# A change to a kernel

A Trainium2 kernel in raw Bass. Each change is traced through the code before it is run; then its result is given, and at the end why.

## The inputs

From the reference program:

~~~python
kernel_name = 'mk_audio_tower_d1_tok_audfeat1024_r4_93ba7c'
~~~

The reference program's inputs, by name, type and shape:

~~~text
x: float32 [32, 375, 256]
L0_tok_conv_w: float32 [256, 256, 2]
L0_tok_conv_b: float32 [256]
L0_tok_ln_gamma: float32 [256]
L0_tok_ln_beta: float32 [256]
L0_attn_W_q: float32 [256, 256]
L0_attn_W_k: float32 [256, 256]
L0_attn_W_v: float32 [256, 256]
L0_attn_W_o: float32 [256, 256]
L0_attn_W_down_kv: float32 [256, 64]
L0_attn_W_up_k: float32 [64, 256]
L0_attn_W_up_v: float32 [64, 256]
L0_ffn_gate_w: float32 [16, 256]
L0_ffn_Wg: float32 [16, 1024, 256]
L0_ffn_Wu: float32 [16, 1024, 256]
L0_ffn_Wd: float32 [16, 256, 1024]
L0_ffn_Sg: float32 [512, 256]
L0_ffn_Su: float32 [512, 256]
L0_ffn_Sd: float32 [256, 512]
~~~

## The kernel

This version passes the check below. Parts that the changes do not touch are left out, as marked.

~~~python
import numpy as np
import concourse.bass as bass
from concourse import mybir
from contextlib import ExitStack
F32, F16, I32 = mybir.dt.float32, mybir.dt.float16, mybir.dt.int32
ALU = mybir.AluOpType
ACT = mybir.ActivationFunctionType
AX = mybir.AxisListType
B, S, D = 32, 188, 256
HT = S // 2
TILES = 2 * B
T = B * S
NH, HD = 16, 16
E, CAP = 16, 2 * T // 16
FF, SF = 4 * D, 2 * D
DL = 64
ROW = D + E
WSCALE = 64.0
HSCALE = 4.0
EPS = 1e-5
RING = 4
CG = 4
CH = T // 8
NJ = CH // HT
SLOT_A, SLOT_B = 24, 32
# ... lines 26 to 31 stand in the diff
CW = 3 * 128
HS = CW // 2
TAIL = S - 128
C_ID, C_ONES, C_LOW, C_DECAY = 0, 128, 256, 384
C_TOK = C_DECAY + 3 * S
C_BIT = C_TOK + 64
# ... lines 38 to 40 left out
C_ALL = C_EPS64 + 1
W_CONV, W_Q, W_K, W_V, W_O = 0, 1024, 1536, 2048, 2560
W_GATE = 3072
W_SG = W_GATE + 2 * E
W_SU, W_SD = W_SG + 2 * SF, W_SG + 4 * SF
W_ALL = W_SD + 4 * D
class Chain:
    def __init__(self, eng, sem):
        self.eng, self.sem, self.base, self.n = eng, sem, 0, 0
    def link(self, ins):
        self.mark(ins)
        self.wait()
    def mark(self, ins):
        ins.then_inc(self.sem, 1)
        self.n += 1
    def wait(self):
        self.eng.wait_ge(self.sem, self.base + self.n)
    def enter(self, i, per):
        self.start, self.per, self.n = self.base + self.n, per, 0
        self.base = self.start + i * per
    def leave(self, trips):
        assert self.n == self.per, (self.n, self.per)
        self.base, self.n = self.start + trips * self.per, 0
def build(nc, x_t, conv_w, conv_b, gamma, beta, wq, wk_t, wv_t, wo, w_down, w_up_k, w_up_v, gate, s_g, s_u, s_d,
          e_g, e_u, e_d, const, select, blank, value_rows, out):
    xtab = nc.dram_tensor("token_table", (T, ROW), F32)
    sctab = nc.dram_tensor("score_table", (E, T), F32)
# ... lines 68 to 71 left out
    with ctx:
        def sb(name, shape, dt=F32):
            return ctx.enter_context(nc.sbuf_tensor(name, shape, dt))
        def sem(name):
            return ctx.enter_context(nc.semaphore(name))
        PSUM = ctx.enter_context(nc.psum_tensor("psum", [128, 8 * 512], F32))
        bank = [PSUM[:, 512 * i:512 * (i + 1)] for i in range(8)]
        C = sb("constants", [128, C_ALL])
        ident = C[:, C_ID:C_ID + 128]
        H = sb("hidden", [128, TILES, D])
        MV = sb("mean_var", [128, TILES, 2])
        RSTD = sb("rstd", [128, TILES, 1])
        WH = sb("weights_hi", [128, W_ALL], F16)
        WL = sb("weights_lo", [128, W_ALL], F16)
        ARENA = sb("arena", [128, 25000])
        class Place:
            def __init__(self, at=0):
                self.at = at
            def __call__(self, cols, dt=F32):
                words = cols if dt in (F32, I32) else (cols + 1) // 2
                v = ARENA[:, self.at:self.at + words]
                self.at += words
                assert self.at <= 25000, self.at
                return v if dt == F32 else v.bitcast(dt)
# ... lines 96 to 114 left out
        at2.at = W_ALL
# ... lines 116 to 128 left out
        OTH, OTL = at2(2 * S, F16), at2(2 * S, F16)
        AGGR2 = at2(4)
        STAT2 = [at2(6) for _ in range(2)]
        at2.at = max(at2.at, at0.at)
# ... lines 133 to 165 stand in the diff
        WEH = [HW[:, i * 3072:(i + 1) * 3072].bitcast(F16) for i in range(2)]
        WEL = [HW[:, 6144 + i * 3072:6144 + (i + 1) * 3072].bitcast(F16) for i in range(2)]
        EO = [HW[:, 12288 + i * 1536:12288 + (i + 1) * 1536] for i in range(2)]
        at6 = Place()
# ... lines 170 to 178 left out
        met = {}
        def meet(eng):
            eng.drain().then_inc(engines_met, 1)
            met[id(eng)] = met.get(id(eng), 0) + 5
            eng.wait_ge(engines_met, met[id(eng)])
# ... lines 184 to 193 left out
        def split3(hi_a, lo_a, hi_b, lo_b):
            return ((hi_a, hi_b), (lo_a, hi_b), (hi_a, lo_b))
# ... lines 196 to 209 left out
        WBK = bank[4:6]
# ... lines 211 to 228 left out
        def conv_groups(eng, body):
            body(0, 0, 0)
            body(1, 1, 1)
            with eng.Fori(1, B // 4 - 1) as i:
                body(2 * i, 0, 2)
                body(2 * i + 1, 1, 2)
            body(B // 2 - 2, 0, 3)
# ... lines 236 to 250 stand in the diff
        idx_done, ones_ready = sem("idx_done"), sem("ones_ready")
        w_in = [sem(f"w_in{i}") for i in range(3)]
        wh_ready = [sem(f"wh_ready{i}") for i in range(3)]
        wl_ready = [sem(f"wl_ready{i}") for i in range(3)]
        idx_ready, xg_in, xg_set = sem("idx_ready"), [sem("xg_in0"), sem("xg_in1")], sem("xg_set")
        xgt_done, xgh_ready, xgl_ready = sem("xgt_done"), sem("xgh_ready"), sem("xgl_ready+2")
# ... lines 257 to 269 stand in the diff
                body(2 * i + 1, 1, False, False)
                body(2 * i + 2, 0, False, False)
            body(E - 1, 1, False, True)
# ... lines 273 to 280 stand in the diff
        @block.sync
        def _(sp):
            sp.dma_start(C[:, :], const).then_inc(const_in, 16)
# ... lines 284 to 288 left out
            for dst, src in ((BIAS, conv_b), (GAM, gamma), (BET, beta)):
                sp.dma_start(dst, src.rearrange("(a n) -> a n", a=1).broadcast_to((128, D))).then_inc(bias_in, 16)
# ... lines 291 to 294 left out
            sp.dma_start(WS[:, W_GATE:W_SG].rearrange("p (c n) -> p c n", c=2), gate.rearrange("(c p) n -> p c n", p=128)).then_inc(weights_in, 16)
# ... lines 296 to 331 left out
            def spread_halves(b, par):
# ... lines 333 to 356 left out
                if valid(c):
# ... lines 358 to 362 left out
                    for g in range(4):
                        sp.dma_start(RD[64 * (g % 2):64 * (g % 2) + 64, g // 2 * S:(g // 2 + 1) * S],
                                     heads[g].unsqueeze(1).broadcast_to((4, HD, S))).then_inc(rd_in, 16)
# ... lines 366 to 392 stand in the diff
                sp.dma_start(WST[:, i * 2048:(i + 1) * 2048], src[e, :, :]).then_inc(w_in[i], 16)
            for i in range(3):
                load(0, i)
            with sp.Fori(1, E) as e:
# ... lines 397 to 402 left out
        def _(pool):
# ... lines 404 to 440 left out
            def divide(c):
                if valid(c):
                    pool.wait_ge(od_in, 32 * c + 32)
                    pool.wait_ge(rd_in, 64 * c + 64)
                    nc.gpsimd.tensor_tensor(ON, OD, RD, ALU.mult).then_inc(on_ready, 1)
# ... lines 446 to 449 left out
            def batch(b, par):
# ... lines 451 to 455 left out
                low(KS2[:, 2 * S:4 * S], KF, KS2[:, 0:2 * S], kh_ready, b + 3, kl_ready)
# ... lines 457 to 474 stand in the diff
                nc.gpsimd.memset(XG[par], 0.0).then_inc(xg_set, 1)
            pool.wait_ge(xg_set, 2)
            def list_slots(place, e, par, count):
                nc.gpsimd.tensor_copy(place[par], IDX[:, e, :]).then_inc(idx_ready, 1)
                pool.wait_ge(idx_ready, count)
                hold(pool)
            def gather(par, m):
                n = slot_rows(m)
                nc.gpsimd.indirect_dma_start(
                    XG[par][0:n, m * ROW:(m + 1) * ROW], None, xtab[:, :],
                    bass.IndirectOffsetOnAxis(ap=IDXG[par][0:n, m:m + 1], axis=0)).then_inc(xg_in[par], 16)
# ... lines 486 to 520 left out
        def _(act):
            def copy(dst, src, scale=1.0):
                return nc.scalar.activation(dst, src, ACT.Copy, scale=scale)
# ... lines 524 to 582 left out
            def values(c, par):
                if not valid(c):
                    return
                act.wait_ge(vf_ready, c + 1)
                if isinstance(c, int) and c < 2:
                    act.wait_ge(blanks_in, 16 * 9)
                at_least(act, weighed, 4 * c - 4)
                for t, p0, n, q0, at, h2 in ((0, 0, 128, 0, 0, 0), (1, 64, 64, 0, 0, 1), (2, 0, 64, 64, 0, 1), (1, 0, TAIL, 0, D, 0), (2, 64, TAIL, 0, D, 1)):
                    src = VF[q0:q0 + n, at:at + D].rearrange("p (a h d) -> p a h d", h=2, d=HD)[:, :, h2, :]
                    dst = V[par][p0:p0 + n, :].rearrange("p (t a w) -> p t a w", t=3, w=32)[:, t, :, 0:HD]
                    last = copy(dst, src)
                last.then_inc(v_ready, 1)
# ... lines 595 to 631 left out
                        high(KS2[:, 0:2 * S], KF, b + 3, kf_ready, kh_ready, k_out)
# ... lines 633 to 663 stand in the diff
                copy(rows, rows, C[0:HT, C_ROW:C_ROW + 1]).then_inc(hot_row, 1)
            meet(act)
            def high_weights(e, i, h, par):
                act.wait_ge(w_in[i], 16 * e + 16)
                c = slice((2 * i + h) * 1024, (2 * i + h + 1) * 1024)
                copy(WEH[par][:, c], WST[:, c], WSCALE).then_inc(wh_ready[i], 1)
            def high_tokens(e):
                for i in range(4):
                    act.wait_ge(xgt_done, 4 * e + i + 1)
                    c, t0, n = i % 2, 512 * (i // 2), (512, CAP - 512)[i // 2]
                    copy(XGH[:, c * CAP + t0:c * CAP + t0 + n], bank[6 + c][:, 0:n]).then_inc(xgh_ready, 1)
            def expert(e, par, first, last):
                for s in range(17):
                    if s < 16:
                        act.wait_ge(egu_done, 16 * e + s + 1)
                        act.wait_ge(ehf_ready, 16 * e + s + 1)
                        nc.scalar.activation(EGEL[s % 2], bank[2 * (s % 2)][:, 0:CHUNK], ACT.Gelu, scale=1.0 / WSCALE).then_inc(egel_ready, 1)
# ... lines 681 to 695 left out
        def _(dve):
# ... lines 697 to 828 left out
            def batch(b, par):
                for j in range(HP):
# ... lines 831 to 844 left out
                    elif j == 7:
# ... lines 846 to 961 stand in the diff
                par = q % 2
                if q >= 2:
                    dve.wait_ge(hot_used, q - 1)
                bo = BO[par][0:HT, :].rearrange("p (b j w) -> p b j w", b=SLOT_B, j=NJ)
# ... lines 966 to 972 left out
                nc.vector.tensor_tensor(ao[:, 0], ao[:, 1], quarter(TH16, q).unsqueeze(1).broadcast_to((HT, SLOT_A, NJ, 8 * QE)),
                                        ALU.mult).then_inc(hot_ready, 1)
# ... lines 975 to 1028 left out
        def _(pe):
            mm = nc.tensor.matmul
# ... lines 1031 to 1176 left out
            def batch(b, par):
                for j in range(HP):
                    scores(b, par, j)
                    take_max(b, par, j)
                    turned_scores(b, par, j)
                    weigh(b, par, j)
# ... lines 1183 to 1269 stand in the diff
                bo = BO[par][0:HT, :].rearrange("p (b w) -> p b w", b=SLOT_B)
                ao = AO[par][0:HT, :].rearrange("p (ha w) -> p ha w", ha=2 * SLOT_A)
                for j in range(NJ):
# ... lines 1273 to 1333 left out
def constants():
# ... lines 1335 to 1340 left out
    for t in range(3):
        at = t * 128 + p
# ... lines 1343 to 1383 left out
~~~

## The check

Each version is built for the chip and then run in the instruction-level simulator with its race detector on. The run must end, and the outputs must be finite and agree with the reference within bounds. A version can fail by a data race, a semaphore race, a deadlock, NaN or inf, wrong values, a read of memory that it has not written, or a refusal by the build. The simulator fills memory that was never written with NaN and refuses most reads of bytes that still belong to an earlier tile.

## Change 1, to the kernel above

~~~diff
--- before.py
+++ after.py
@@ -26,6 +26,15 @@
 SLOT_TILES = 6
 GROUP = 4
 CHUNK = 2 * S
+KS = T // CHUNK
+STEPS = 4 * KS
+PREP = 15
+WHOLE = 5
+QUADS = 4
+FIRST = 23
+ROUNDS = 30
+QE = 4
+QC = QE * 64
 HP = NH // 2
 LEAD = 11
 KR = 3 * HD
@@ -133,33 +142,28 @@
         MT = [at2(S, F16) for _ in range(2)]
         V = [at2(3 * HP * 32) for _ in range(2)]
         at3 = Place()
-        XTOK = {"hi": at3(2 * T, F16), "lo": at3(2 * T, F16)}
-        TOKH, TOKL = (v.rearrange("p (c n) -> p c n", c=2) for v in XTOK.values())
-        at4 = Place(at3.at)
-        ROWS = [at3(2 * GROUP * ROW) for _ in range(2)]
-        LMAX, LSUM, LINV = at3(8), at3(8), at3(8)
-        LEXP = at3(8 * E)
+        TOKH, TOKL = (at3(2 * T, F16).rearrange("p (k c n) -> p k c n", k=KS, c=2) for _ in range(2))
+        prep = at3.at
+        XR = [at3(2 * D) for _ in range(RING)]
+        PSC = at3(TILES * E)
+        LT = at3(CHUNK)
+        SCT = [at3(2 * HT) for _ in range(2)]
+        LMAX, LSUM, LINV = at3(E), at3(E), at3(E)
         SD2 = at3(TILES)
-        SCT = [at3(2 * GROUP * HT) for _ in range(2)]
-        SC8 = at4(CH)
-        HIT = at4(CH)
-        BITI, THR, CAND, GAIN, COUNT = at4(32, I32), at4(1, I32), at4(1, I32), at4(1, I32), at4(1)
-        search_end = at4.at
-        SGEL, SHF = [at4(CHUNK) for _ in range(2)], [at4(CHUNK) for _ in range(RING)]
-        SHH = [at4(4 * CHUNK, F16) for _ in range(2)]
-        SHL = [at4(4 * CHUNK, F16) for _ in range(2)]
-        SOUT = [at4(4 * D) for _ in range(2)]
-        at5 = Place()
-        QE = 4
-        QC = QE * 64
-        BO = [at5(SLOT_B * QC, F16) for _ in range(2)]
-        assert at5.at <= at4.at
-        at5 = Place(search_end)
+        SC8, HIT = at3(CH), at3(CH)
+        BITI, THR, CAND, GAIN, COUNT = at3(32, I32), at3(1, I32), at3(1, I32), at3(1, I32), at3(1)
+        CGT, CEQ, NEED, LASTC, OFF = at3(1), at3(1), at3(1), at3(1), at3(1)
+        I32T, ILOW = (Place(at3.at + i * CHUNK)(E // QE * SLOT_A) for i in range(2))
+        SGEL, SHF = [at3(CHUNK) for _ in range(2)], [at3(CHUNK) for _ in range(RING)]
+        SHH, SHL = ([at3(4 * CHUNK, F16) for _ in range(2)] for _ in range(2))
+        SOUT = [at3(4 * D) for _ in range(2)]
+        at5 = Place(prep)
         ONE, EQ, RANK = at5(CH), at5(CH), at5(CH)
-        CGT, CEQ, NEED, LASTC, OFF = at5(1), at5(1), at5(1), at5(1), at5(1)
-        SLI, SAI = at5(8 * 128, I32), at5(8 * 128, I32)
-        A16, B16, TH16 = (at5(8 * 128, F16) for _ in range(3))
-        I32T, ILOW = (at5(E // QE * SLOT_A) for _ in range(2))
+        SLI, TH16 = at5(8 * 128, I32), at5(8 * 128, F16)
+        SAI = Place(prep)(8 * 128, I32)
+        A16 = Place(prep + 2 * CH)(8 * 128, F16)
+        B16 = Place(prep + 2 * CH + 512)(8 * 128, F16)
+        BO = [Place(i * T)(SLOT_B * QC, F16) for i in range(2)]
         HW = H[:, :, :].rearrange("p t n -> p (t n)")
         AO = [HW[:, i * 24 * QC:(i + 1) * 24 * QC].bitcast(F16) for i in range(2)]
         IDX = sb("slot_tokens", [128, E, SLOT_TILES], I32)
@@ -236,15 +240,17 @@
             body(B // 2 - 1, 1, 3)
         def hsplit(ap):
             return ap.rearrange("p (t n) -> p t n", t=2)
-        row_ready, rt_done, rth_ready, rtl_ready = sem("row_ready"), sem("rt_done"), sem("rth_ready"), sem("rtl_ready+2")
-        lg_done, lmax_done, lsub_done, lexp_done = sem("lg_done"), sem("lmax_done"), sem("lsub_done"), sem("lexp_done")
+        row_ready, row_out = [sem("row_ready0"), sem("row_ready1")], [sem(f"row_out{i}") for i in range(RING)]
+        rt_done, rth_ready, rtl_ready = sem("rt_done"), sem("rth_ready"), sem("rtl_ready")
+        lg_done, lt_ready, lb_done = sem("lg_done"), sem("lt_ready"), sem("lb_done")
+        lmax_done, lsub_done, lexp_done = sem("lmax_done"), sem("lsub_done"), sem("lexp_done")
         lsum_done, score_ready, sct_done, sct_ready = sem("lsum_done"), sem("score_ready"), sem("sct_done"), sem("sct_ready")
         rstd2_in, rstd2_done = sem("sd_of_h1"), sem("rstd_of_h1")
-        table_out = [sem("table_out0+32"), sem("table_out1+32")]
+        score_out, sct_out = sem("score_out"), sem("sct_out")
         sc8_in, gu_done, gel_ready, hf_ready, hh_ready, hl_ready = (
-            sem(n) for n in ("sc8_in", "gu_done", "gel_ready", "hf_ready+2", "hh_ready", "hl_ready+4"))
-        down_done, sh_added = sem("down_done"), sem("sh_added+2")
-        sh_out = [sem("sh_out0+16"), sem("sh_out1+16")]
+            sem(n) for n in ("sc8_in", "gu_done", "gel_ready", "hf_ready", "hh_ready", "hl_ready"))
+        down_done, sh_added = sem("down_done"), sem("sh_added")
+        sh_out = [sem("sh_out0"), sem("sh_out1")]
         search, count_ready, total_done = sem("search"), sem("count_ready"), sem("total_done")
         slots, gt_total, offs_done, slot_t_done, hot_ready, hot_used, hot_a, hot_row = (
             sem(n) for n in ("slots", "gt_total", "offs_done", "slot_t_done", "hot_ready", "hot_used", "hot_a", "hot_row"))
@@ -257,13 +263,6 @@
         egu_done, egel_ready, ehf_ready, ehh_ready, ehl_ready = (
             sem(n) for n in ("egu_done", "egel_ready", "ehf_ready+2", "ehh_ready", "ehl_ready+4"))
         edown_done, eo_ready, scattered, wt_ready = sem("edown_done"), sem("eo_ready+2"), sem("scattered"), sem("wt_ready")
-        ROWS3 = [v.rearrange("p (t n) -> p t n", n=ROW) for v in ROWS]
-        GB = 8
-        KS = T // CHUNK
-        def pairs(eng, n, body):
-            with eng.Fori(0, n // 2) as i:
-                body(2 * i, 0)
-                body(2 * i + 1, 1)
         def experts_loop(eng, body):
             body(0, 0, True, False)
             with eng.Fori(0, E // 2 - 1) as i:
@@ -273,8 +272,19 @@
         def slot_rows(m):
             return 128 if m < SLOT_TILES - 1 else CAP - 128 * (SLOT_TILES - 1)
         down_bank = (4, 5, 0, 1, 2, 3)
-        def token_columns(k):
-            return bass.ts(k, CHUNK)
+        def tokens(b):
+            return b // 2, slice(b % 2 * S, b % 2 * S + S)
+        def turned_rows(b):
+            return bank[6 + b % 2][:, 0:2 * S].rearrange("p (c n) -> p c n", c=2)
+        def normal_rows(eng, tensor_scalar, b):
+            if b >= RING:
+                eng.wait_ge(rt_done, b - RING + 1)
+                eng.wait_ge(row_out[b % RING], 16 * (b // RING))
+            for qt in range(2):
+                t = 2 * b + qt
+                last = tensor_scalar(XR[b % RING][0:HT, qt * D:(qt + 1) * D], H[0:HT, t, :], MV[0:HT, t, 0:1],
+                                     RSTD[0:HT, t, :], ALU.subtract, ALU.mult)
+            last.then_inc(row_ready[b % 2], 1)
         passed = sem("waits_passed")
         def hold(eng):
             eng.sem_inc(passed, 1)
@@ -366,27 +376,48 @@
                 write(k_dram, b + 3, KS2, kl_ready, k_out)
             batches(sp, spread_halves)
             meet(sp)
-            def group(g, par):
-                sp.wait_ge(score_ready, g + 1)
-                hold(sp)
-                sp.dma_start(xtab[bass.ts(g, 2 * GROUP * HT), :].rearrange("(t p) n -> p t n", p=HT), ROWS3[par][0:HT, :, :]).then_inc(table_out[par], 16)
-                sp.wait_ge(sct_ready, g + 1)
-                hold(sp)
-                sp.dma_start(sctab[:, bass.ts(g, 2 * GROUP * HT)], SCT[par][0:E, :]).then_inc(table_out[par], 16)
-            pairs(sp, GB, group)
+            def rows_out(b):
+                sp.wait_ge(row_ready[b % 2], b // 2 + 1)
+                sp.dma_start(xtab[b * S:(b + 1) * S, 0:D].rearrange("(t p) n -> p t n", p=HT),
+                             XR[b % RING][0:HT, :].rearrange("p (t n) -> p t n", t=2)).then_inc(row_out[b % RING], 16)
+            def scores_out(q):
+                sp.wait_ge(score_ready, q + 1)
+                sp.dma_start(xtab[q * 16 * HT:(q + 1) * 16 * HT, D:ROW].rearrange("(t p) n -> p t n", p=HT),
+                             PSC[0:HT, q * 16 * E:(q + 1) * 16 * E].rearrange("p (t n) -> p t n", n=E)).then_inc(score_out, 16)
+            def turned_scores_out(q):
+                sp.wait_ge(sct_ready, q + 1)
+                for h in range(2):
+                    sp.dma_start(sctab[:, (2 * q + h) * CH:(2 * q + h + 1) * CH].rearrange("e (t n) -> t e n", n=HT),
+                                 SCT[q % 2][:, h * HT:(h + 1) * HT]).then_inc(sct_out, 16)
+            def chunk_out(k):
+                sp.wait_ge(sh_added, 2 * k + 2)
+                sp.dma_start(out[k * CHUNK:(k + 1) * CHUNK, :].rearrange("(t p) n -> p t n", p=HT),
+                             SOUT[k % 2][0:HT, :].rearrange("p (t n) -> p t n", t=4)).then_inc(sh_out[k % 2], 16)
+            for b in range(RING):
+                rows_out(b)
+            for s in range(STEPS):
+                k, m = divmod(s, 4)
+                if RING + 2 * s < B:
+                    rows_out(RING + 2 * s)
+                    rows_out(RING + 2 * s + 1)
+                if m == 2 and 1 <= k <= QUADS:
+                    scores_out(k - 1)
+                if m == 0 and 2 <= k <= QUADS + 1:
+                    turned_scores_out(k - 2)
+                if s == 4 * QUADS + 4:
+                    sp.wait_ge(sct_out, 32 * QUADS)
+                    sp.dma_start(SC8, sctab[:, :].rearrange("e (c n) -> (e c) n", c=8)).then_inc(sc8_in, 16)
+                if m == 3 and 1 <= k <= WHOLE:
+                    chunk_out(k - 1)
+                if m == 2 and k >= WHOLE + 2:
+                    chunk_out(k - 2)
+            for k in range(KS - 2, KS):
+                chunk_out(k)
             for par in range(2):
-                sp.wait_ge(table_out[par], 32 * (GB // 2 + 1))
-            meet(sp)
-            sp.dma_start(SC8, sctab[:, :].rearrange("e (c n) -> (e c) n", c=8)).then_inc(sc8_in, 16)
-            def chunk(k, par):
-                sp.wait_ge(sh_added, 2 * k + 4)
-                hold(sp)
-                sp.dma_start(out[bass.ts(k, CHUNK), :].rearrange("(t p) n -> p t n", p=HT),
-                             SOUT[par][0:HT, :].rearrange("p (t n) -> p t n", t=4)).then_inc(sh_out[par], 16)
-            pairs(sp, KS, chunk)
-            for par in range(2):
-                sp.wait_ge(sh_out[par], 16 * (KS // 2 + 1))
-            meet(sp)
+                sp.wait_ge(sh_out[par], 16 * (KS // 2))
+            for i in range(RING):
+                sp.wait_ge(row_out[i], 16 * (B // RING))
+            sp.wait_ge(score_out, 16 * QUADS)
             meet(sp)
             def load(e, i):
                 src = (e_g, e_u, e_d)[i]
@@ -457,18 +488,25 @@
                 divide(b - 1)
             batches(pool, batch)
             meet(pool)
-            meet(pool)
             def low_hidden(dst, f, hi, ready_in, count, ready):
                 pool.wait_ge(ready_in, count)
                 nc.gpsimd.tensor_tensor(dst, f, hi, ALU.subtract).then_inc(ready, 1)
-            def chunk(k, par):
-                for m in range(4):
-                    c = slice(m * CHUNK, (m + 1) * CHUNK)
-                    low_hidden(SHL[par][:, c], SHF[m], SHH[par][:, c], hh_ready, 4 * k + m + 1, hl_ready)
-            pool.sem_inc(hl_ready, RING)
-            pairs(pool, KS, chunk)
-            meet(pool)
-            nc.gpsimd.memset(ONE, 1.0).then_inc(ones_ready, 1)
+            pool.wait_ge(rstd2_done, 1)
+            normal_rows(pool, nc.gpsimd.tensor_scalar, 1)
+            normal_rows(pool, nc.gpsimd.tensor_scalar, 3)
+            for s in range(STEPS):
+                k, m = divmod(s, 4)
+                if RING + 2 * s < B:
+                    normal_rows(pool, nc.gpsimd.tensor_scalar, RING + 2 * s + 1)
+                c = slice(m * CHUNK, (m + 1) * CHUNK)
+                low_hidden(SHL[k % 2][:, c], SHF[m], SHH[k % 2][:, c], hh_ready, s + 1, hl_ready)
+                if s == FIRST:
+                    pool.wait_ge(rt_done, B)
+                    for i in range(RING):
+                        pool.wait_ge(row_out[i], 16 * (B // RING))
+                    pool.wait_ge(score_out, 16 * QUADS)
+                    pool.wait_ge(sct_out, 32 * QUADS)
+                    nc.gpsimd.memset(ONE, 1.0).then_inc(ones_ready, 1)
             meet(pool)
             pool.sem_inc(ehl_ready, RING)
             for par in range(2):
@@ -633,31 +671,40 @@
             batches(act, batch)
             meet(act)
             nc.scalar.activation(SD2[0:HT, :], MV[0:HT, :, 1], ACT.Sqrt, bias=C[0:HT, C_EPS:C_EPS + 1]).then_inc(rstd2_in, 1)
-            def group(g, par):
-                for j in range(GROUP):
-                    act.wait_ge(rt_done, GROUP * g + j + 1)
-                    hold(act)
-                    copy(TOKH[:, :, bass.ts(GROUP * g + j, S)], WBK[j % 2][:, 0:2 * S].rearrange("p (c n) -> p c n", c=2)).then_inc(rth_ready, 1)
-                act.wait_ge(lsub_done, g + 1)
-                nc.scalar.activation(LEXP[0:HT, :], LEXP[0:HT, :], ACT.Exp, scale=1.0 / WSCALE).then_inc(lexp_done, 1)
-                act.wait_ge(sct_done, g + 1)
-                act.wait_ge(table_out[par], 16 * g + 32 - 16 * par)
-                for i in range(2):
-                    last = copy(SCT[par][0:E, i * 376:(i + 1) * 376], bank[6 + i][0:E, 0:376])
-                last.then_inc(sct_ready, 1)
-            pairs(act, GB, group)
-            meet(act)
-            def chunk(k, par):
-                for m in range(5):
-                    if m < 4:
-                        act.wait_ge(gu_done, 4 * k + m + 1)
-                        act.wait_ge(hf_ready, 4 * k + m + 1)
-                        nc.scalar.activation(SGEL[m % 2], bank[2 * (m % 2)][:, 0:CHUNK], ACT.Gelu, scale=1.0 / WSCALE).then_inc(gel_ready, 1)
-                    if m > 0:
-                        act.wait_ge(hf_ready, 4 * k + m + 2)
-                        copy(SHH[par][:, (m - 1) * CHUNK:m * CHUNK], SHF[m - 1]).then_inc(hh_ready, 1)
-            pairs(act, KS, chunk)
-            meet(act)
+            def high_rows(b):
+                act.wait_ge(rt_done, b + 1)
+                k, at = tokens(b)
+                copy(TOKH[:, k, :, at], turned_rows(b)).then_inc(rth_ready, 1)
+            high_rows(0)
+            high_rows(1)
+            for s in range(STEPS):
+                k, m = divmod(s, 4)
+                act.wait_ge(gu_done, s + 1)
+                if s >= 2:
+                    act.wait_ge(hf_ready, s - 1)
+                nc.scalar.activation(SGEL[s % 2], bank[2 * (s % 2)][:, 0:CHUNK], ACT.Gelu, scale=1.0 / WSCALE).then_inc(gel_ready, 1)
+                if s < PREP:
+                    high_rows(2 * s + 2)
+                if m == 1 and 1 <= k <= QUADS:
+                    act.wait_ge(lsub_done, k)
+                    v = PSC[0:HT, (k - 1) * 16 * E:k * 16 * E]
+                    nc.scalar.activation(v, v, ACT.Exp, scale=1.0 / WSCALE).then_inc(lexp_done, 1)
+                act.wait_ge(hf_ready, s + 1)
+                if m == 0 and k >= 2:
+                    act.wait_ge(down_done, 4 * k - 4)
+                copy(SHH[k % 2][:, m * CHUNK:(m + 1) * CHUNK], SHF[m]).then_inc(hh_ready, 1)
+                if s < PREP:
+                    high_rows(2 * s + 3)
+                if m == 3 and 1 <= k <= QUADS:
+                    act.wait_ge(sct_done, k)
+                    if k >= 3:
+                        act.wait_ge(sct_out, 32 * (k - 2))
+                    copy(SCT[(k - 1) % 2], bank[5][:, 0:2 * HT]).then_inc(sct_ready, 1)
+                if m == 3 and k < QUADS:
+                    act.wait_ge(lg_done, k + 1)
+                    if k >= 1:
+                        act.wait_ge(lb_done, k)
+                    copy(LT, bank[4][:, 0:CHUNK]).then_inc(lt_ready, 1)
             for q in range(E // QE):
                 rows = AO[q % 2][0:HT, SLOT_A * QC:2 * SLOT_A * QC]
                 act.wait_ge(hot_ready, q + 1)
@@ -846,116 +893,132 @@
                         keep_moments(b - 2)
             batches(dve, batch)
             meet(dve)
-            dve.sem_inc(rtl_ready, 2)
-            for par in range(2):
-                dve.sem_inc(table_out[par], 32)
             dve.wait_ge(rstd2_in, 1)
             nc.vector.reciprocal(RSTD[0:HT, :, 0], SD2[0:HT, :]).then_inc(rstd2_done, 1)
             dve.wait_ge(rstd2_done, 1)
-            def group(g, par):
-                dve.wait_ge(table_out[par], 16 * g + 32 - 16 * par)
-                hold(dve)
-                for j in range(GROUP):
-                    for qt in range(2):
-                        t = 2 * GROUP * g + 2 * j + qt
-                        last = nc.vector.tensor_scalar(ROWS3[par][0:HT, 2 * j + qt, 0:D], H[0:HT, t, :], MV[0:HT, t, 0:1],
-                                                       RSTD[0:HT, t, :], ALU.subtract, ALU.mult)
-                    last.then_inc(row_ready, 1)
-                for j in range(GROUP):
-                    dve.wait_ge(rth_ready, GROUP * g + j + 1)
-                    at = bass.ts(GROUP * g + j, S)
-                    nc.vector.tensor_tensor(TOKL[:, :, at], WBK[j % 2][:, 0:2 * S].rearrange("p (c n) -> p c n", c=2),
-                                            TOKH[:, :, at], ALU.subtract).then_inc(rtl_ready, 1)
-                dve.wait_ge(lg_done, g + 1)
-                logits = bank[2 + par][0:HT, 0:8 * E].rearrange("p (t n) -> p t n", n=E)
-                exps = LEXP[0:HT, :].rearrange("p (t n) -> p t n", n=E)
-                def spread(v):
-                    return v[0:HT, :].unsqueeze(2).broadcast_to((HT, 8, E))
-                nc.vector.tensor_reduce(LMAX[0:HT, :], logits, AX.X, ALU.max).then_inc(lmax_done, 1)
-                dve.wait_ge(lmax_done, g + 1)
-                nc.vector.tensor_tensor(exps, logits, spread(LMAX), ALU.subtract).then_inc(lsub_done, 1)
-                dve.wait_ge(lexp_done, g + 1)
+            def low_rows(b):
+                dve.wait_ge(rth_ready, b + 1)
+                k, at = tokens(b)
+                nc.vector.tensor_tensor(TOKL[:, k, :, at], turned_rows(b), TOKH[:, k, :, at], ALU.subtract).then_inc(rtl_ready, 1)
+            def logits_less_max(q):
+                dve.wait_ge(lb_done, q + 1)
+                logits = bank[5][0:HT, :].rearrange("p (j g w) -> p j g w", j=4, g=4)[:, :, :, 0:E]
+                most = LMAX[0:HT, :].rearrange("p (j g) -> p j g", j=4)
+                exps = PSC[0:HT, q * 16 * E:(q + 1) * 16 * E].rearrange("p (g j e) -> p j g e", g=4, j=4)
+                nc.vector.tensor_reduce(most, logits, AX.X, ALU.max).then_inc(lmax_done, 1)
+                dve.wait_ge(lmax_done, q + 1)
+                nc.vector.tensor_tensor(exps, logits, most.unsqueeze(3).broadcast_to((HT, 4, 4, E)), ALU.subtract).then_inc(lsub_done, 1)
+            def scores_of(q):
+                exps = PSC[0:HT, q * 16 * E:(q + 1) * 16 * E].rearrange("p (t n) -> p t n", n=E)
+                dve.wait_ge(lexp_done, q + 1)
                 nc.vector.tensor_reduce(LSUM[0:HT, :], exps, AX.X, ALU.add).then_inc(lsum_done, 1)
-                dve.wait_ge(lsum_done, 2 * g + 1)
+                dve.wait_ge(lsum_done, 2 * q + 1)
                 nc.vector.reciprocal(LINV[0:HT, :], LSUM[0:HT, :]).then_inc(lsum_done, 1)
-                dve.wait_ge(lsum_done, 2 * g + 2)
-                nc.vector.tensor_tensor(ROWS3[par][0:HT, :, D:ROW], exps, spread(LINV), ALU.mult).then_inc(score_ready, 1)
-            pairs(dve, GB, group)
-            meet(dve)
-            dve.sem_inc(hf_ready, 2)
-            dve.sem_inc(sh_added, 2)
-            for par in range(2):
-                dve.sem_inc(sh_out[par], 16)
+                dve.wait_ge(lsum_done, 2 * q + 2)
+                nc.vector.tensor_tensor(exps, exps, LINV[0:HT, :].unsqueeze(2).broadcast_to((HT, 16, E)), ALU.mult).then_inc(score_ready, 1)
+            def down_out(k, i):
+                dve.wait_ge(down_done, 4 * k + 2 * i + 2)
+                if i == 0 and k >= 2:
+                    dve.wait_ge(sh_out[k % 2], 16 * (k // 2))
+                nc.vector.scalar_tensor_tensor(
+                    SOUT[k % 2][0:HT, i * 2 * D:(i + 1) * 2 * D], bank[4 + i][0:HT, :], 1.0 / (WSCALE * HSCALE),
+                    H[0:HT, 4 * k + 2 * i:4 * k + 2 * i + 2, :].rearrange("p t n -> p (t n)"), ALU.mult, ALU.add).then_inc(sh_added, 1)
             find = Chain(dve, search)
             find.mark(nc.vector.tensor_copy(BITI, C[:, C_BIT:C_BIT + 32]))
             find.link(nc.vector.memset(THR, 0))
-            dve.wait_ge(sc8_in, 16)
-            def count(it):
-                find.link(nc.vector.tensor_tensor(CAND, THR, BITI[:, bass.ds(it, 1)], ALU.bitwise_or))
+            def decide(r):
+                dve.wait_ge(total_done, r + 1)
+                find.link(nc.vector.tensor_scalar(GAIN, bank[7][:, 0:1], float(CAP), C[:, C_BIT + r:C_BIT + r + 1], ALU.is_ge, ALU.mult))
+                find.link(nc.vector.tensor_tensor(THR, THR, GAIN, ALU.bitwise_or))
+            def count(r):
+                if r == 0:
+                    dve.wait_ge(sc8_in, 16)
+                find.link(nc.vector.tensor_tensor(CAND, THR, BITI[:, r:r + 1], ALU.bitwise_or))
                 nc.vector.tensor_scalar(HIT, SC8, CAND.bitcast(F32), None, ALU.is_ge, ALU.add, accum_out=COUNT).then_inc(count_ready, 1)
-            def decide(it):
-                dve.wait_ge(total_done, it + 1)
-                find.link(nc.vector.tensor_scalar(GAIN, bank[7][:, 0:1], float(CAP), C[:, bass.ds(C_BIT + it, 1)], ALU.is_ge, ALU.mult))
-                find.link(nc.vector.tensor_tensor(THR, THR, GAIN, ALU.bitwise_or))
-            def down_out(k, par, i):
-                dve.wait_ge(down_done, 2 * k + i + 1)
-                if i == 0:
-                    dve.wait_ge(sh_out[par], 8 * k + 16 - 8 * par)
-                nc.vector.scalar_tensor_tensor(
-                    SOUT[par][0:HT, i * 2 * D:(i + 1) * 2 * D], bank[4 + i][0:HT, :], 1.0 / (WSCALE * HSCALE),
-                    H[0:HT, bass.ts(2 * k + i, 2), :].rearrange("p t n -> p (t n)"), ALU.mult, ALU.add).then_inc(sh_added, 1)
-            def chunk(k, par, first):
-                for m in range(4):
-                    if m % 2 == 0:
-                        count(2 * k + m // 2)
-                    dve.wait_ge(gel_ready, 4 * k + m + 1)
-                    dve.wait_ge(hl_ready, 4 * k + m + 1)
-                    nc.vector.scalar_tensor_tensor(SHF[m], bank[2 * (m % 2) + 1][:, 0:CHUNK], HSCALE / WSCALE, SGEL[m % 2],
-                                                   ALU.mult, ALU.mult).then_inc(hf_ready, 1)
-                    if m % 2 == 1:
-                        decide(2 * k + m // 2)
-                    if m >= 2 and not first:
-                        down_out(k - 1, 1 - par, m - 2)
-            chunk(0, 0, True)
-            with dve.Fori(0, KS // 2 - 1) as i2:
-                find.enter(i2, 12)
-                chunk(2 * i2 + 1, 1, False)
-                chunk(2 * i2 + 2, 0, False)
-            find.leave(KS // 2 - 1)
-            chunk(KS - 1, 1, False)
-            for i in range(2):
-                down_out(KS - 1, 1, i)
-            meet(dve)
             step = Chain(dve, slots)
             thr = THR.bitcast(F32)
-            nc.vector.tensor_scalar(HIT, SC8, thr, None, ALU.is_gt, ALU.add, accum_out=CGT).then_inc(slots, 1)
-            step.n += 1
-            step.link(nc.vector.tensor_scalar(EQ, SC8, thr, None, ALU.is_equal, ALU.add, accum_out=CEQ))
-            dve.wait_ge(ones_ready, 1)
-            step.mark(nc.vector.tensor_tensor_scan(RANK, ONE, EQ, 0.0, ALU.mult, ALU.add))
-            dve.wait_ge(gt_total, 1)
-            step.link(nc.vector.tensor_scalar(NEED, bank[0][:, 0:1], -1.0, float(CAP), ALU.mult, ALU.add))
-            step.link(nc.vector.tensor_tensor(NEED, NEED, bank[1][:, 0:1], ALU.subtract))
-            step.link(nc.vector.scalar_tensor_tensor(EQ, RANK, NEED, EQ, ALU.is_le, ALU.mult))
-            step.link(nc.vector.tensor_tensor(HIT, HIT, EQ, ALU.add))
-            step.link(nc.vector.tensor_tensor_scan(RANK, ONE, HIT, 0.0, ALU.mult, ALU.add))
-            step.link(nc.vector.tensor_copy(LASTC, RANK[:, CH - 1:CH]))
-            dve.wait_ge(offs_done, 1)
-            step.link(nc.vector.tensor_copy(OFF, bank[2][:, 0:1]))
-            step.link(nc.vector.scalar_tensor_tensor(RANK, RANK, OFF, HIT, ALU.add, ALU.mult))
-            step.link(nc.vector.tensor_scalar(RANK, RANK, -1.0, None, ALU.add))
-            dve.wait_ge(slot_t_done, 1)
-            for i in range(2):
-                step.mark(nc.vector.tensor_copy(SLI[0:HT, i * 512:(i + 1) * 512], bank[4 + i][0:HT, :]))
-            step.wait()
-            step.mark(nc.vector.tensor_scalar(SAI[0:HT, :], SLI[0:HT, :], 5, None, ALU.arith_shift_right))
-            step.link(nc.vector.tensor_scalar(SLI[0:HT, :], SLI[0:HT, :], 31, None, ALU.bitwise_and))
-            step.mark(nc.vector.tensor_copy(A16[0:HT, :], SAI[0:HT, :]))
-            step.mark(nc.vector.tensor_copy(B16[0:HT, :], SLI[0:HT, :]))
             tok = C[0:HT, C_TOK:C_TOK + 64].rearrange("p (j c) -> p j c", c=8)
-            step.mark(nc.vector.tensor_copy(TH16[0:HT, :].rearrange("p (j e c) -> p j e c", e=E, c=8),
-                                            tok.unsqueeze(2).broadcast_to((HT, NJ, E, 8))))
-            step.wait()
+            def above_threshold():
+                step.mark(nc.vector.tensor_scalar(HIT, SC8, thr, None, ALU.is_gt, ALU.add, accum_out=CGT))
+                step.link(nc.vector.tensor_scalar(EQ, SC8, thr, None, ALU.is_equal, ALU.add, accum_out=CEQ))
+            def first_of_equal():
+                dve.wait_ge(gt_total, 1)
+                step.link(nc.vector.tensor_scalar(NEED, bank[6][:, 0:1], -1.0, float(CAP), ALU.mult, ALU.add))
+                step.link(nc.vector.tensor_tensor(NEED, NEED, bank[6][:, 1:2], ALU.subtract))
+                step.link(nc.vector.scalar_tensor_tensor(EQ, RANK, NEED, EQ, ALU.is_le, ALU.mult))
+                step.link(nc.vector.tensor_tensor(HIT, HIT, EQ, ALU.add))
+            def ranks_of_hits():
+                step.link(nc.vector.tensor_tensor_scan(RANK, ONE, HIT, 0.0, ALU.mult, ALU.add))
+                step.link(nc.vector.tensor_copy(LASTC, RANK[:, CH - 1:CH]))
+            def slots_of_hits():
+                dve.wait_ge(offs_done, 1)
+                step.link(nc.vector.tensor_copy(OFF, bank[7][:, 0:1]))
+                step.link(nc.vector.scalar_tensor_tensor(RANK, RANK, OFF, HIT, ALU.add, ALU.mult))
+                step.link(nc.vector.tensor_scalar(RANK, RANK, -1.0, None, ALU.add))
+            def whole_slots():
+                dve.wait_ge(slot_t_done, 1)
+                for i in range(2):
+                    step.mark(nc.vector.tensor_copy(SLI[0:HT, i * 512:(i + 1) * 512], bank[6 + i][0:HT, :]))
+                step.wait()
+                step.link(nc.vector.tensor_scalar(SAI[0:HT, :], SLI[0:HT, :], 5, None, ALU.arith_shift_right))
+            def parts_of_slots():
+                step.mark(nc.vector.tensor_copy(A16[0:HT, :], SAI[0:HT, :]))
+                step.link(nc.vector.tensor_scalar(SLI[0:HT, :], SLI[0:HT, :], 31, None, ALU.bitwise_and))
+                step.link(nc.vector.tensor_copy(B16[0:HT, :], SLI[0:HT, :]))
+            normal_rows(dve, nc.vector.tensor_scalar, 0)
+            normal_rows(dve, nc.vector.tensor_scalar, 2)
+            low_rows(0)
+            low_rows(1)
+            done = FIRST + ROUNDS
+            for s in range(STEPS):
+                k, m = divmod(s, 4)
+                dve.wait_ge(gel_ready, s + 1)
+                if s >= RING:
+                    dve.wait_ge(hl_ready, s - RING + 1)
+                nc.vector.scalar_tensor_tensor(SHF[m], bank[2 * (s % 2) + 1][:, 0:CHUNK], HSCALE / WSCALE, SGEL[s % 2],
+                                               ALU.mult, ALU.mult).then_inc(hf_ready, 1)
+                if s < PREP:
+                    low_rows(2 * s + 2)
+                if RING + 2 * s < B:
+                    normal_rows(dve, nc.vector.tensor_scalar, RING + 2 * s)
+                if s < PREP:
+                    low_rows(2 * s + 3)
+                if FIRST < s <= done:
+                    decide(s - FIRST - 1)
+                if FIRST <= s < done:
+                    count(s - FIRST)
+                if m == 2 and 1 <= k <= WHOLE:
+                    down_out(k - 1, 0)
+                    down_out(k - 1, 1)
+                if m == 3 and k > WHOLE:
+                    down_out(k - 1, 0)
+                if m == 1 and k > WHOLE + 1:
+                    down_out(k - 2, 1)
+                if m == 0 and 1 <= k <= QUADS:
+                    logits_less_max(k - 1)
+                if m == 1 and 1 <= k <= QUADS:
+                    scores_of(k - 1)
+                if s == done:
+                    dve.wait_ge(ones_ready, 1)
+                    step.mark(nc.vector.tensor_copy(TH16[0:HT, :].rearrange("p (j e c) -> p j e c", e=E, c=8),
+                                                    tok.unsqueeze(2).broadcast_to((HT, NJ, E, 8))))
+                if s == done + 1:
+                    above_threshold()
+                if s == done + 2:
+                    step.link(nc.vector.tensor_tensor_scan(RANK, ONE, EQ, 0.0, ALU.mult, ALU.add))
+                if s == done + 3:
+                    first_of_equal()
+                if s == done + 4:
+                    ranks_of_hits()
+                if s == done + 5:
+                    slots_of_hits()
+                if s == done + 6:
+                    whole_slots()
+                if s == done + 7:
+                    parts_of_slots()
+            down_out(KS - 2, 1)
+            down_out(KS - 1, 0)
+            down_out(KS - 1, 1)
             def quarter(v, q):
                 return v[0:HT, :].rearrange("p (j w) -> p j w", j=NJ)[:, :, q * 8 * QE:(q + 1) * 8 * QE]
             for q in range(E // QE):
@@ -1183,87 +1246,110 @@
                     job(b, par, j)
             batches(pe, batch)
             meet(pe)
-            def logits(b, j, par):
-                pe.wait_ge(rtl_ready, b + 3)
-                hold(pe)
-                for qt in range(2):
-                    at = bass.ds(b * S + qt * HT, HT)
+            def turn_rows(b):
+                pe.wait_ge(row_ready[b % 2], b // 2 + 1)
+                if b >= 2:
+                    pe.wait_ge(rtl_ready, b - 1)
+                for c in range(2):
+                    for qt in range(2):
+                        last = nc.tensor.transpose(bank[6 + b % 2][:, c * S + qt * HT:c * S + (qt + 1) * HT],
+                                                   XR[b % RING][0:HT, qt * D + c * 128:qt * D + (c + 1) * 128], ident[0:HT, 0:HT])
+                last.then_inc(rt_done, 1)
+            def gate_up(k, m):
+                for i, w0 in enumerate((W_SG, W_SU)):
                     n = 0
                     for c in range(2):
-                        w = slice(W_GATE + c * E, W_GATE + (c + 1) * E)
-                        for a, w_ in split3(TOKH[:, c, at], TOKL[:, c, at], WH[:, w], WL[:, w]):
-                            last = mm(bank[2 + par][0:HT, (2 * j + qt) * E:(2 * j + qt + 1) * E], a, w_, start=n == 0, stop=n == 5)
+                        w = slice(w0 + c * SF + m * 128, w0 + c * SF + (m + 1) * 128)
+                        for w_, a in split3(WH[:, w], WL[:, w], TOKH[:, k, c, :], TOKL[:, k, c, :]):
+                            last = mm(bank[2 * (m % 2) + i][:, 0:CHUNK], w_, a, start=n == 0, stop=n == 5)
                             n += 1
-                return last
-            def group(g, par):
-                for j in range(GROUP + 1):
-                    if j < GROUP:
-                        b = GROUP * g + j
-                        pe.wait_ge(row_ready, b + 1)
-                        pe.wait_ge(rtl_ready, b + 1)
-                        for c in range(2):
-                            for qt in range(2):
-                                last = nc.tensor.transpose(WBK[j % 2][:, c * S + qt * HT:c * S + (qt + 1) * HT],
-                                                           ROWS3[par][0:HT, 2 * j + qt, c * 128:(c + 1) * 128], ident[0:HT, 0:HT])
-                        last.then_inc(rt_done, 1)
-                    if j > 0:
-                        last = logits(GROUP * g + j - 1, j - 1, par)
+                last.then_inc(gu_done, 1)
+            def down(n_):
+                k, i, u = n_ // 4, n_ // 2 % 2, n_ % 2
+                if i + u == 0:
+                    pe.wait_ge(hl_ready, 4 * k + 4)
+                if u == 0 and k >= 1:
+                    pe.wait_ge(sh_added, 2 * k + i - 1)
+                if u == 0 and i == 1 and k < QUADS:
+                    pe.wait_ge(lsub_done, k + 1)
+                if u == 0 and i == 1 and k == QUADS:
+                    pe.wait_ge(sct_ready, QUADS)
+                n = 0
+                for c in range(4):
+                    w = slice(W_SD + c * D, W_SD + (c + 1) * D)
+                    x = slice(c * CHUNK + (2 * i + u) * HT, c * CHUNK + (2 * i + u + 1) * HT)
+                    for a, w_ in split3(SHH[k % 2][:, x], SHL[k % 2][:, x], WH[:, w], WL[:, w]):
+                        last = mm(bank[4 + i][0:HT, u * D:(u + 1) * D], a, w_, start=n == 0, stop=n == 11)
+                        n += 1
+                last.then_inc(down_done, 1)
+            def turned_logits(q):
+                pe.wait_ge(rtl_ready, 8 * q + 8)
+                if q >= 1:
+                    pe.wait_ge(sh_added, 2 * q - 1)
+                n = 0
+                for c in range(2):
+                    w = slice(W_GATE + c * E, W_GATE + c * E + 32)
+                    for low_w, low_x in ((False, False), (True, False), (False, True)):
+                        for g in range(4):
+                            last = mm(bank[4][32 * g:32 * g + 32, 0:CHUNK], (WL if low_w else WH)[:, w],
+                                      (TOKL if low_x else TOKH)[:, 4 * q + g, c, :], start=n == 0, stop=n == 5)
+                        n += 1
                 last.then_inc(lg_done, 1)
-                pe.wait_ge(score_ready, g + 1)
-                for t in range(2 * GROUP):
-                    last = nc.tensor.transpose(bank[6 + t // 4][0:E, (t % 4) * HT:(t % 4 + 1) * HT], ROWS3[par][0:HT, t, D:ROW], ident[0:HT, 0:HT])
+            def logits_back(q):
+                pe.wait_ge(lt_ready, q + 1)
+                if q >= 1:
+                    pe.wait_ge(sct_ready, q)
+                for j in range(4):
+                    last = nc.tensor.transpose(bank[5][0:HT, j * 128:(j + 1) * 128], LT[:, j * HT:(j + 1) * HT], ident)
+                last.then_inc(lb_done, 1)
+            def turn_scores(q):
+                pe.wait_ge(score_ready, q + 1)
+                pe.wait_ge(sh_added, 2 * q + 2)
+                for h in range(2):
+                    at = (2 * q + h) * 8 * E
+                    last = nc.tensor.transpose(bank[5][:, h * HT:(h + 1) * HT], PSC[0:HT, at:at + 8 * E], ident[0:HT, 0:HT])
                 last.then_inc(sct_done, 1)
-            pairs(pe, GB, group)
-            meet(pe)
-            def down(k, par):
-                for i in range(2):
-                    if i == 0:
-                        pe.wait_ge(hl_ready, 4 * k + 4 + RING)
-                    pe.wait_ge(sh_added, 2 * k + i + 1)
-                    for u in range(2):
-                        n = 0
-                        for c in range(4):
-                            w = slice(W_SD + c * D, W_SD + (c + 1) * D)
-                            x = slice(c * CHUNK + (2 * i + u) * HT, c * CHUNK + (2 * i + u + 1) * HT)
-                            for a, w_ in split3(SHH[par][:, x], SHL[par][:, x], WH[:, w], WL[:, w]):
-                                last = mm(bank[4 + i][0:HT, u * D:(u + 1) * D], a, w_, start=n == 0, stop=n == 11)
-                                n += 1
-                    last.then_inc(down_done, 1)
-            def chunk(k, par, first):
-                for m in range(4):
-                    pe.wait_ge(hf_ready, 4 * k + m + 1)
-                    hold(pe)
-                    for i, w0 in enumerate((W_SG, W_SU)):
-                        n = 0
-                        for c in range(2):
-                            w = slice(w0 + c * SF + m * 128, w0 + c * SF + (m + 1) * 128)
-                            for w_, a in split3(WH[:, w], WL[:, w], TOKH[:, c, token_columns(k)], TOKL[:, c, token_columns(k)]):
-                                last = mm(bank[2 * (m % 2) + i][:, 0:CHUNK], w_, a, start=n == 0, stop=n == 5)
-                                n += 1
-                    last.then_inc(gu_done, 1)
-                    if m % 2 == 1:
-                        pe.wait_ge(count_ready, 2 * k + m // 2 + 1)
-                        mm(bank[7][:, 0:1], C[:, C_ONES:C_ONES + 128], COUNT, start=True, stop=True).then_inc(total_done, 1)
-                    if m == 1 and not first:
-                        down(k - 1, 1 - par)
-            def chunk_pairs(eng, body):
-                body(0, 0, True)
-                with eng.Fori(0, KS // 2 - 1) as i:
-                    body(2 * i + 1, 1, False)
-                    body(2 * i + 2, 0, False)
-                body(KS - 1, 1, False)
-            chunk_pairs(pe, chunk)
-            down(KS - 1, 1)
-            meet(pe)
-            pe.wait_ge(slots, 2)
-            mm(bank[0][:, 0:1], C[:, C_ONES:C_ONES + 128], CGT, start=True, stop=True)
-            mm(bank[1][:, 0:1], C[:, C_LOW:C_LOW + 128], CEQ, start=True, stop=True).then_inc(gt_total, 1)
-            pe.wait_ge(slots, 9)
-            mm(bank[2][:, 0:1], C[:, C_LOW:C_LOW + 128], LASTC, start=True, stop=True).then_inc(offs_done, 1)
-            pe.wait_ge(slots, 12)
-            for j in range(NJ):
-                last = nc.tensor.transpose(bank[4 + j // 4][0:HT, (j % 4) * 128:(j % 4 + 1) * 128], RANK[:, j * HT:(j + 1) * HT], ident)
-            last.then_inc(slot_t_done, 1)
+            turn_rows(0)
+            turn_rows(1)
+            done = FIRST + ROUNDS
+            for s in range(STEPS):
+                k, m = divmod(s, 4)
+                if m == 0:
+                    pe.wait_ge(rtl_ready, 2 * k + 2)
+                if s >= 2:
+                    pe.wait_ge(hf_ready, s - 1)
+                gate_up(k, m)
+                if s < PREP:
+                    turn_rows(2 * s + 2)
+                    turn_rows(2 * s + 3)
+                if m == 0 and 1 <= k <= QUADS:
+                    logits_back(k - 1)
+                if m == 3 and 1 <= k <= QUADS:
+                    turn_scores(k - 1)
+                if m == 3 and k < QUADS:
+                    turned_logits(k)
+                if m == 1 and 1 <= k <= WHOLE:
+                    for i in range(4):
+                        down(4 * k - 4 + i)
+                if s >= 4 * WHOLE + 5:
+                    down(s - 5)
+                if FIRST < s <= done:
+                    pe.wait_ge(count_ready, s - FIRST)
+                    mm(bank[7][:, 0:1], C[:, C_ONES:C_ONES + 128], COUNT, start=True, stop=True).then_inc(total_done, 1)
+                if s == done + 2:
+                    pe.wait_ge(slots, 3)
+                    mm(bank[6][:, 0:1], C[:, C_ONES:C_ONES + 128], CGT, start=True, stop=True)
+                    mm(bank[6][:, 1:2], C[:, C_LOW:C_LOW + 128], CEQ, start=True, stop=True).then_inc(gt_total, 1)
+                if s == done + 5:
+                    pe.wait_ge(slots, 10)
+                    mm(bank[7][:, 0:1], C[:, C_LOW:C_LOW + 128], LASTC, start=True, stop=True).then_inc(offs_done, 1)
+                if s == done + 6:
+                    pe.wait_ge(slots, 13)
+                    for j in range(NJ):
+                        last = nc.tensor.transpose(bank[6 + j // 4][0:HT, (j % 4) * 128:(j % 4 + 1) * 128], RANK[:, j * HT:(j + 1) * HT], ident)
+                    last.then_inc(slot_t_done, 1)
+            for n_ in range(STEPS - 5, STEPS):
+                down(n_)
             for q in range(E // QE):
                 par = q % 2
                 pe.wait_ge(hot_row, q + 1)
~~~

### Trace

1. Inventory, in diff order.
 - Constants: KS=16, STEPS=64, PREP=15, WHOLE=5, QUADS=4, FIRST=23, ROUNDS=30.
 - Arena: TOKH/TOKL are chunk-major; XR, PSC, LT, SCT, SC8, HIT and SGEL..SOUT come from one Place. ONE/EQ/RANK/SLI/TH16 lie over XR/PSC/LT/SCT, BO over TOKH/TOKL, I32T/ILOW over SGEL.
 - Semaphores: `row_ready` two, `row_out` four, `sh_out` two, `score_out` and `sct_out` one each; preset increments dropped.
 - Helpers: `normal_rows`, `turned_rows` (banks 6, 7).
 - SP, Pool, Act, DVE and PE: three phases become one unrolled loop of 64 steps; two meets per engine removed.

2. Arena space. Words: 12032 (TOK), 14080 (XR), 15104 (PSC), 15480 (LT), 15856 (SCT), 15904 (LMAX, LSUM, LINV), 15968 (SD2), 17472 (SC8, HIT), 17513 (small ones), 18265 (SGEL), 19769 (SHF), 22777 (SHH, SHL), 24825 (SOUT). That is 99300 of 100000 bytes, so the assert holds.

3. Overlays from prep=12032: ONE to 12784, EQ to 13536, RANK to 14288, SLI to 15312, TH16 to 15824. Is anything underneath still in use? At s=23 Pool waits for `rt_done` 32, all `row_out`, `score_out` 64 and `sct_out` 128, then raises `ones_ready`. DVE waits for that at s=53, before TH16, EQ and RANK. LT's reader is covered by `lb_done`, which DVE waits for.

4. B16 spans 14048..14560 and its source SLI starts at 14288, so `tensor_copy(B16, SLI)` overlaps itself. In ascending order, element i is written at 14048+i/2 and read at 14288+i, so the read stays ahead. The Trainium skill warns that a two-port mode splits a VectorE copy in halves: the second half would write 14304+k/2 while the first reads 14288+k, which can overtake for the first few words. Whether the simulator models that cannot be read from the code. This is a possible fault on silicon and a weak one for the check.

5. Row pipeline. At step s DVE writes row pair 4+2s and Pool 5+2s. Each waits for `rt_done` b-3 and `row_out[b % 4]` at 16*(b//4). For b=4 that needs `rt_done` 1 and the first write of slot 0; for b=31, `rt_done` 28 and 112. The slot is not written out again before this wait, so one DMA per semaphore is in flight. PE turns rows 2s+2 and 2s+3 after `rtl_ready` b-1, which frees bank 6+b%2; Act reads before DVE through `rth_ready`. The last is 2*14+3=31.

6. Gate/up banks. Step s reuses banks of s-2; `hf_ready` s-1 means DVE finished s-2, and Act's Gelu came before that. SHF[m] is protected by `hl_ready` s-3. SHH at k>=2, m=0 waits for `down_done` 4k-4, the last of chunk k-2. For k=7 that is down(23), issued by PE at s=28, the same step, and PE needs only earlier hidden work there. No cycle.

7. Banks 4 and 5. For q=1: `turned_logits` at s=7 waits for `sh_added` 1 (DVE s=6); `logits_back` at s=8 waits for `lt_ready` 2 and `sct_ready` 1; down i=1 at s=9 waits for `lsub_done` 2 (DVE s=8); `turn_scores` at s=11 waits for `sh_added` 4 (DVE s=10). For chunk 4, `sct_ready` 4 covers bank 5. Late pace: down(24) at s=29 needs `sh_added` 11, from DVE s=27; the tail's down(60) needs 29, from s=63. No deadlock.

8. `turned_logits` reads 32 columns from W_GATE+c*E; for c=1 these run into W_SG, which is written, and the extra rows are skipped by `[:, :, :, 0:E]`. Each quadrant gets its own start matmul at n=0, and the skill clears bits per bank and quadrant, so the four groups do not clear one another.

9. Search. 30 rounds, s=23..53; count r is answered by PE at s=r+24 and decided there. Whether columns 30 and 31 of C_BIT carried needed bits stands in left-out lines; no verdict rests on that. Slot counts: TH16 1, threshold 3, scan 4, equals 8, LASTC 10, RANK 13, matching PE's 3, 10, 13.

10. Meets: each engine lost two, on SP, Pool and Act from four to two where printed. BO over TOK follows `down_done` 64, after the last gate_up.

11. DMA shapes. `turned_scores_out` has destination [8,16,94] and source [128,94]. The passing RD load pairs a [64,S] side with a (4,HD,S) side, so unequal shapes of equal count can build. `sc8_in` follows `sct_out` 128, all of it.

12. Does one `sct_out` tell Act that SCT slot 0 is free? Each q issues two DMAs of +16 from `SCT[q % 2]`, all on `sct_out`. Act at k=3 (s=15) runs `act.wait_ge(sct_out, 32 * (k - 2))`, that is 32, then overwrites SCT[0] for q=2. SP issues q=0's pair at step 8 and q=1's at step 12. The latter needs only `sct_ready` 2, given by Act at s=11, well before s=15. So four DMAs, worth 64, may be in flight when 32 is awaited.

13. Is there another ordering of q=0 before q=1? SP's waits between steps 8 and 12 are on `row_ready`, `score_ready` and `sh_added`; none waits on `sct_out` until s=20. Act at s=11 (k=2) skips the wait. `row_out` waits concern other DMAs, whose completion does not prove this pair complete.

14. The Trainium skill says a DMA's semaphore is raised separately by up to 16 engines, that completion is not FIFO per issuing engine, and that two in-flight DMAs sharing a semaphore can pass a wait early. So q=1's increments can meet the 32 meant for q=0. The same holds at k=4 (s=19): 64 is awaited while q=2's pair, issued at SP step 16, may already count. The removed code had `table_out[par]`, one per slot; `row_out` and `sh_out` keep that form, `sct_out` does not.

15. Weighing. Step 12 is an ambiguous wait in the issue structure itself, with a write-after-read on SCT behind it. The self-overlap in step 4 ranks below. No deadlock or space fault appeared. The expected failure is a semaphore race on `sct_out` at Act's s=15; the doubt is whether the detector treats one queue's DMAs as ordered.

Verdict before the run: it fails with a semaphore race (chance of passing: 23 in 100).

### Result

The version failed with a semaphore race.

~~~text
SemaphoreRace: Activation (I-2743) waits for semaphore $200 sct_out >= 32, which can be met by SP (I-698) (incremented it to 16), SP (I-699) (incremented it to 32) and also by SP (I-721) (incremented it to 48), SP (I-722) (incremented it to 64): on hardware the wait may pass after either.
~~~

## Trying a fix

Steps 12 to 14 found this fault. I-698 and I-699 are the pair of q=0 from `SCT[0]`, I-721 and I-722 the pair of q=1 from `SCT[1]`. All four raise `sct_out`, so Activation's wait for 32 is ambiguous. Each slot needs its own semaphore, counted per slot in all three waits.

~~~diff
--- before.py
+++ after.py
@@ -247,5 +247,5 @@
         lsum_done, score_ready, sct_done, sct_ready = sem("lsum_done"), sem("score_ready"), sem("sct_done"), sem("sct_ready")
         rstd2_in, rstd2_done = sem("sd_of_h1"), sem("rstd_of_h1")
-        score_out, sct_out = sem("score_out"), sem("sct_out")
+        score_out, sct_out = sem("score_out"), [sem("sct_out0"), sem("sct_out1")]
         sc8_in, gu_done, gel_ready, hf_ready, hh_ready, hl_ready = (
             sem(n) for n in ("sc8_in", "gu_done", "gel_ready", "hf_ready", "hh_ready", "hl_ready"))
@@ -389,5 +389,5 @@
                 for h in range(2):
                     sp.dma_start(sctab[:, (2 * q + h) * CH:(2 * q + h + 1) * CH].rearrange("e (t n) -> t e n", n=HT),
-                                 SCT[q % 2][:, h * HT:(h + 1) * HT]).then_inc(sct_out, 16)
+                                 SCT[q % 2][:, h * HT:(h + 1) * HT]).then_inc(sct_out[q % 2], 16)
             def chunk_out(k):
                 sp.wait_ge(sh_added, 2 * k + 2)
@@ -406,5 +406,6 @@
                     turned_scores_out(k - 2)
                 if s == 4 * QUADS + 4:
-                    sp.wait_ge(sct_out, 32 * QUADS)
+                    for par in range(2):
+                        sp.wait_ge(sct_out[par], 32 * (QUADS // 2))
                     sp.dma_start(SC8, sctab[:, :].rearrange("e (c n) -> (e c) n", c=8)).then_inc(sc8_in, 16)
                 if m == 3 and 1 <= k <= WHOLE:
@@ -506,5 +507,6 @@
                         pool.wait_ge(row_out[i], 16 * (B // RING))
                     pool.wait_ge(score_out, 16 * QUADS)
-                    pool.wait_ge(sct_out, 32 * QUADS)
+                    for par in range(2):
+                        pool.wait_ge(sct_out[par], 32 * (QUADS // 2))
                     nc.gpsimd.memset(ONE, 1.0).then_inc(ones_ready, 1)
             meet(pool)
@@ -699,5 +701,5 @@
                     act.wait_ge(sct_done, k)
                     if k >= 3:
-                        act.wait_ge(sct_out, 32 * (k - 2))
+                        act.wait_ge(sct_out[(k - 1) % 2], 32 * ((k - 1) // 2))
                     copy(SCT[(k - 1) % 2], bank[5][:, 0:2 * HT]).then_inc(sct_ready, 1)
                 if m == 3 and k < QUADS:
~~~

Activation waits for 32 on slot 0 at k=3 and on slot 1 at k=4. The slot's next pair follows that wait through `sct_ready`, so it cannot fill the count. SP and Pool await 64 on both slots, which is every increment. One more semaphore is taken; the printed declarations suggest room. The overlap of B16 with SLI from step 4 remains, and a fault in later steps may have been hidden, but neither looks likely to fail the check. Chance of passing: 76 in 100.

The patched version stopped with an error in the simulator.

~~~text
RuntimeError: an output partially overlaps an input of the same instruction, and the vector engine reads the input through two read interfaces, one per half of the outermost free dim longer than 1 (contiguous dims merged, first half rounded up): one half would read bytes that the other half writes, or that it has itself already written. Use disjoint tensors, an exact alias, or a layout in which each half of the output overlaps only the same half of the input and every byte is written after it is read.
~~~

### A second try, on top of the first

The run got past the semaphore race, so that fault no longer stops it; a second one, which it hid, now shows. The message tells of a vector instruction whose output partly overlaps its input. It is the one of step 4: `tensor_copy(B16, SLI)`. With `prep` 12032 and CH 752, B16 starts at `prep + 2 * CH + 512`, 14048, and ends at 14560, while SLI covers 14288 to 15312. The second half of the output starts at 14304, on words that the first read interface has yet to read. The change set this off by placing B16 over RANK and the start of SLI. A repair has to supply 512 words clear of SLI and A16. Directly behind SAI, which ends at 13056, A16 fits to 13568 and B16 to 14080, inside the dead EQ and RANK.

~~~diff
--- before.py
+++ after.py
@@ -162,6 +162,6 @@
         SLI, TH16 = at5(8 * 128, I32), at5(8 * 128, F16)
         SAI = Place(prep)(8 * 128, I32)
-        A16 = Place(prep + 2 * CH)(8 * 128, F16)
-        B16 = Place(prep + 2 * CH + 512)(8 * 128, F16)
+        A16 = Place(prep + 8 * 128)(8 * 128, F16)
+        B16 = Place(prep + 8 * 128 + 512)(8 * 128, F16)
         BO = [Place(i * T)(SLOT_B * QC, F16) for i in range(2)]
         HW = H[:, :, :].rearrange("p t n -> p (t n)")
~~~

Both halves now end below SLI at 14288, and SAI, A16, B16, SLI and TH16 are pairwise disjoint. RANK's last reader is PE's transpose, covered by `slot_t_done` before SAI is written; EQ's readers are earlier instructions of DVE, waited for through `slots`. The other printed vector operations overlap exactly or not at all. No space total grows. What remains is a later fault in the parts that neither run reached, or columns of C_BIT in left-out lines. Chance of passing: 85 in 100.

The patched version passed the check.

The pass confirms both patches together: slot semaphores for `sct_out`, and B16 clear of SLI. The patched version was not run on a chip. Both faults are cured, and the pipeline stays whole at the price of one more semaphore. The first forecast held that the B16 overlap was not "likely to fail the check"; the second run refused it. The passing run shows nothing wrong from the C_BIT columns in left-out lines.

## Why change 1 failed

Two rules decide the case.

The first is the Trainium skill's, on its DMA page: a DMA raises its semaphore engine by engine, and completion is not FIFO per issuing engine, so in-flight DMAs that share one semaphore can pass a wait early. Before the change `table_out[par]` kept the two slots apart.

The second is in the skill's VectorE page: a copy within SBUF may run in a two-port mode that reads and writes both halves at once, so a partly overlapping output does not behave like one ascending loop. For `tensor_copy(B16, SLI)`, word 14304+k/2 is written while 14288+k is read, so words 14304 to 14319 can be lost. Before the change SLI and B16 were separate parts of one Place.

A chip could be harmed by both: Act may overwrite `SCT[0]` while its DMA still reads, spoiling `sctab`, and B16 may receive wrong parts of slots. How often is not run.

The trace in hindsight. The verdict was right, and steps 12 to 14 decided it: s=8, 12 and 15, and the missing `sct_out` wait before s=20 recount correctly.

The first result settles the doubt in step 15: the checker does not treat the increments of these DMAs, all of one queue, as ordered. Step 9 left the C_BIT columns to left-out lines and rested nothing on them.

Step 4 had the second fault, with sound addresses, but weighed it too low: it called the overlap weak for the check, and step 15 ranked it below the race. Once the race was gone, the simulator refused it. The patched version has B16 at 13568 to 14080, clear of SLI at 14288.

To carry over. When barriers and phase loops are flattened into one pipeline, check for each double-buffered DMA source whether the next slot's DMAs can be issued before the wait that frees the first, and without any wait for the first slot's DMAs to complete; if so, one shared counting semaphore cannot tell the slots apart. When buffers are overlaid to save space, check also whether a vector instruction's output partly overlaps its own input. Where the instruction may read that input in two halves at once, the overlap is safe only if each half of the output meets only the same half of the input and every byte is written after it is read.
